# A change to a kernel

A Trainium2 kernel in raw Bass. Each change is traced through the code before it is run; then its result is given, and at the end why.

## The inputs

From the reference program:

~~~python
kernel_name = 'mk_perceiver_d1_seqx_r2_905a87'
~~~

The reference program's inputs, by name, type and shape:

~~~text
x: float32 [16, 128, 512]
ctx_1024: float32 [16, 2048, 512]
L0_xattn_w_cq: float32 [512]
L0_xattn_b_cq: float32 []
L0_xattn_w_c: float32 [512]
L0_xattn_b_c: float32 []
L0_xattn_w_q: float32 [512]
L0_xattn_b_q: float32 []
L0_xattn_W_l: float32 [512, 2048]
L0_xattn_b_l: float32 [512]
L0_attn_Wq: float32 [512, 512]
L0_attn_Wk: float32 [512, 512]
L0_attn_Wv: float32 [512, 512]
L0_ffn_Wg: float32 [512, 32]
L0_ffn_W1: float32 [32, 512, 256]
L0_ffn_W2: float32 [32, 256, 512]
L0_ffn_W3: float32 [32, 512, 256]
L0_ffn_Ws1: float32 [512, 512]
L0_ffn_Ws2: float32 [512, 512]
L0_ffn_Ws3: float32 [512, 512]
~~~

## The kernel

This version passes the check below. Parts that the changes do not touch are left out, as marked.

~~~python
from contextlib import ExitStack
import concourse.bass as bass
from concourse import mybir
ALU = mybir.AluOpType
ACT = mybir.ActivationFunctionType
AX = mybir.AxisListType
F32 = mybir.dt.float32
F32R = mybir.dt.float32r
I32 = mybir.dt.int32
U32 = mybir.dt.uint32
MAX_OVER_PARTITIONS = bass.bass_isa.ReduceOp.max
P = 128
B = 16
D = 512
KD = D // P
CTX = 2048
BANK = 512
EPS = 1e-5
class Tally:
    def __init__(self, sem, per, credit=0):
        self.sem, self.per, self.credit = sem, per, credit
    def value(self, batch, k):
        return batch * self.per + (self.credit + k)
def grant(eng, *tallies):
    for t in tallies:
        if t.credit:
            eng.sem_inc(t.sem, t.credit)
class Memory:
    def __init__(self, nc, stack, phase):
        self.nc, self.stack, self.phase = nc, stack, phase
    def sb(self, name, shape, dt=F32):
        return self.stack.enter_context(self.nc.sbuf_tensor(f"{self.phase}_{name}", shape, dt))
    def ps(self, name, shape):
        return self.stack.enter_context(self.nc.psum_tensor(f"{self.phase}_{name}", shape, F32))
    def sem(self, name):
        return self.stack.enter_context(self.nc.semaphore(f"{self.phase}_{name}"))
    def tally(self, name, per, credit=0):
        return Tally(self.sem(name), per, credit)
def product(nc, out, stationary, moving, first, last):
    (sh, sl), (mh, ml) = stationary, moving
    nc.tensor.matmul(out, sh, mh, start=first, stop=False)
    nc.tensor.matmul(out, sh, ml, start=False, stop=False)
    return nc.tensor.matmul(out, sl, mh, start=False, stop=last)
def cross_attention(nc, x, ctx_rows, ctx_cols, w_cq, w_c, w_q, b_cq, b_c, b_q, W_lT, b_l, ident_in, x1_out):
    QC = CTX // BANK
    RC = 8
    NJ = CTX // RC // P
    KH = KD // 2
    NU = 2 * QC
    UNIT = KH * BANK
# ... lines 51 to 56 stand in the diff
        wl_lo = m.sb("wl_lo", [P, KZ, D], F32R)
        ident = m.sb("ident", [P, P])
        ones = m.sb("ones", [P, P])
        w_c_rows = m.sb("w_c_rows", [P, D])
        b_l_rows = m.sb("b_l_rows", [P, D])
        w_cq_col = m.sb("w_cq_col", [P, KD])
        w_q_col = m.sb("w_q_col", [P, KD])
        biases = m.sb("biases", [P, 3])
        bias_sum = m.sb("bias_sum", [P, 1])
        raw = m.sb("raw", [P, RAW, UNIT])
        ctx_hi = m.sb("ctx_hi", [P, RING, 2, D], F32R)
        ctx_lo = m.sb("ctx_lo", [P, RING, 2, D], F32R)
        x_in = m.sb("x_in", [P, 2, D])
        x_bias = m.sb("x_bias", [P, D])
        c = m.sb("c", [P, D])
        stats = m.sb("stats", [P, 6])
        mean_var = m.sb("mean_var", [P, 2])
        eps_pow = m.sb("eps_pow", [P, 2])
        var_eps = m.sb("var_eps", [P, 1])
        rstd = m.sb("rstd", [P, 1])
        row_dot = m.sb("row_dot", [P, 1])
        cT = m.sb("cT", [P, D])
        cT_held = m.sb("cT_held", [P, D])
        cT_hi = m.sb("cT_hi", [P, D], F32R)
        cT_lo = m.sb("cT_lo", [P, D], F32R)
        cw = m.sb("cw", [P, D])
        cw_hi = m.sb("cw_hi", [P, D], F32R)
        cw_lo = m.sb("cw_lo", [P, D], F32R)
        chunk_max = m.sb("chunk_max", [P, QC])
        neg_max = m.sb("neg_max", [P, 1])
        probs = m.sb("probs", [P, CTX])
        chunk_sum = m.sb("chunk_sum", [P, QC])
        row_sum = m.sb("row_sum", [P, 1])
        row_inv = m.sb("row_inv", [P, 1])
        tok_max = m.sb("tok_max", [P, 1])
        all_max = m.sb("all_max", [P, 1])
        tok_exp = m.sb("tok_exp", [P, 1])
        tok_inv = m.sb("tok_inv", [P, 1])
        q2c = m.sb("q2c", [P, KD])
        probsT_hi = m.sb("probsT_hi", [P, 2, BANK], F32R)
        probsT_lo = m.sb("probsT_lo", [P, 2, BANK], F32R)
        cq2c = m.sb("cq2c", [P, D])
        cq2c_hi = m.sb("cq2c_hi", [P, D], F32R)
        cq2c_lo = m.sb("cq2c_lo", [P, D], F32R)
        c2q = m.sb("c2q", [P, D])
        c2qT_hi = m.sb("c2qT_hi", [P, D], F32R)
        c2qT_lo = m.sb("c2qT_lo", [P, D], F32R)
        cc2q, cc2q_hi, cc2q_lo = cq2c, cq2c_hi, cq2c_lo
        x1 = m.sb("x1", [P, D])
        scores = m.ps("scores", [P, QC, BANK])
        turn = [m.ps("turn0", [P, BANK]), m.ps("turn1", [P, BANK])]
        summed = m.ps("summed", [P, BANK])
        projected = m.ps("projected", [P, BANK])
        tok_sum_ps = scores[:, 0, 8:9]
        q2c_ps = scores[:, 0, 0:KD]
        const_landed = m.sem("const_landed")
        ones_done = m.sem("ones_done")
        bias_done = m.sem("bias_done")
        weight_landed = [m.sem(f"weight_landed{s}") for s in range(RAW)]
        weight_hi = m.sem("weight_hi")
        weight_lo = m.sem("weight_lo")
# ... lines 118 to 124 stand in the diff
        cT_done = m.tally("cT_done", 1)
        cw_done = m.tally("cw_done", KD)
        cT_hi_done = m.tally("cT_hi_done", 1)
        cT_lo_done = m.tally("cT_lo_done", 1)
        cw_hi_done = m.tally("cw_hi_done", 1)
        cw_lo_done = m.tally("cw_lo_done", 1)
        scored = m.tally("scored", QC, QC)
        max_done = m.tally("max_done", QC + 1)
        tok_max_done = m.tally("tok_max_done", 1)
        all_max_done = m.tally("all_max_done", 1)
        exp_done = m.tally("exp_done", QC)
        tok_exp_done = m.tally("tok_exp_done", 1)
        sum_steps = m.tally("sum_steps", 2, 1)
        probs_turned = m.tally("probs_turned", QC, 1)
        probsT_hi_done = m.tally("probsT_hi_done", QC)
        probsT_lo_done = m.tally("probsT_lo_done", QC, QC)
        q2c_summed = m.tally("q2c_summed", 1, 1)
        q2c_steps = m.tally("q2c_steps", 2 + KD)
        cq2c_hi_done = m.tally("cq2c_hi_done", 1)
        cq2c_lo_done = m.tally("cq2c_lo_done", 1)
        held = m.tally("held", 1)
        gathered = m.tally("gathered", QC, QC)
        c_projected = m.tally("c_projected", 2, 2)
        c2q_done = m.tally("c2q_done", 1, 1)
        c2q_turned = m.tally("c2q_turned", 1)
        c2qT_hi_done = m.tally("c2qT_hi_done", 1)
        c2qT_lo_done = m.tally("c2qT_lo_done", 1, 1)
        cc2q_done = m.tally("cc2q_done", 1, 1)
        cc2q_hi_done = m.tally("cc2q_hi_done", 1)
        cc2q_lo_done = m.tally("cc2q_lo_done", 1)
        z_done = m.tally("z_done", 1, 1)
        x1_done = m.tally("x1_done", 1, 1)
# ... lines 157 to 162 stand in the diff
            consts = [(ident[:], ident_in), (w_c_rows[:], w_c[None, :].to_broadcast([P, D])),
                      (b_l_rows[:], b_l[None, :].to_broadcast([P, D])),
                      (biases[:, 0:1], b_cq[None, :].to_broadcast([P, 1])),
                      (biases[:, 1:2], b_c[None, :].to_broadcast([P, 1])),
                      (biases[:, 2:3], b_q[None, :].to_broadcast([P, 1]))]
            for b in range(2):
                sp.dma_start(x_in[:, b, :], x[b]).then_inc(x_landed[b], 16)
            for dst, src in consts:
                sp.dma_start(dst, src).then_inc(const_landed, 16)
            sp.dma_start(w_cq_col[:], w_cq).then_inc(const_landed, 16)
            sp.dma_start(w_q_col[:], w_q).then_inc(const_landed, 16)
            def load_x(b, r):
                sp.wait_ge(x_bias_done.sem, x_bias_done.value(b, -1))
# ... lines 176 to 194 stand in the diff
                             W_lT[:, w * NJ:(w + 1) * NJ, :]).then_inc(weight_landed[w % RAW], 16)
            for h in range(NU):
                if h < RAW:
                    sp.wait_ge(weight_lo, KZ // NJ - RAW + h + 1)
                load_rows(0, h)
            load_cols(1, 0)
            load_cols(1, 1)
            load_cols(1, 2)
            load_cols(1, 3)
            def step(b, r, more):
                if more >= 1:
                    for u in range(RAW, NU):
                        load_cols(b + 1, u)
                    if more >= 2:
                        load_x(b + 2, r)
                    for h in range(NU):
                        load_rows(b + 1, h)
                if more >= 2:
                    load_cols(b + 2, 0)
                    load_cols(b + 2, 1)
                sp.wait_ge(x1_done.sem, x1_done.value(b, 1))
                sp.nop(nofuse=True)
                sp.dma_start(x1_out[b], x1[:]).then_inc(x1_stored.sem, 16)
                if more >= 2:
                    load_cols(b + 2, 2)
                    load_cols(b + 2, 3)
            with sp.Fori(0, B // 2 - 1) as i:
                for r in range(2):
                    step(i * 2 + r, r, 2)
            step(B - 2, 0, 1)
            step(B - 1, 1, 0)
            sp.wait_ge(x1_stored.sem, x1_stored.value(B - 1, 16))
        @block.gpsimd
        def _(pool):
            nc.gpsimd.memset(eps_pow[:, 0:1], EPS)
            nc.gpsimd.memset(eps_pow[:, 1:2], -0.5)
            nc.gpsimd.memset(ones[:], 1.0).then_inc(ones_done, 1)
            pool.wait_ge(ones_done, 1)
            def inverse_spread(b):
                pool.wait_ge(norm_steps.sem, norm_steps.value(b, 2))
                pool.nop(nofuse=True)
                nc.gpsimd.tensor_tensor(var_eps[:], mean_var[:, 1:2], eps_pow[:, 0:1], ALU.add).then_inc(rstd_steps.sem, 1)
                pool.wait_ge(rstd_steps.sem, rstd_steps.value(b, 1))
                pool.nop(nofuse=True)
                nc.gpsimd.tensor_tensor(rstd[:], var_eps[:], eps_pow[:, 1:2], ALU.pow).then_inc(rstd_steps.sem, 1)
            def token_maximum(b):
                pool.wait_ge(tok_max_done.sem, tok_max_done.value(b, 1))
                pool.nop(nofuse=True)
                nc.gpsimd.partition_all_reduce(all_max[:], tok_max[:], P, MAX_OVER_PARTITIONS).then_inc(all_max_done.sem, 1)
            def x_plus_bias(b, r, i):
                pool.wait_ge(x_landed[r], i * 16 + 16)
                pool.wait_ge(x1_done.sem, x1_done.value(b, 0))
                pool.nop(nofuse=True)
                nc.gpsimd.tensor_tensor(x_bias[:], x_in[:, r, :], b_l_rows[:], ALU.add).then_inc(x_bias_done.sem, 1)
            def hold(b):
                pool.wait_ge(cT_done.sem, cT_done.value(b, 1))
                pool.nop(nofuse=True)
                nc.gpsimd.tensor_copy(cT_held[:], cT[:]).then_inc(held.sem, 1)
            def token_part_low(b):
                pool.wait_ge(cq2c_hi_done.sem, cq2c_hi_done.value(b, 1))
                pool.nop(nofuse=True)
                nc.gpsimd.tensor_tensor(cq2c_lo[:], cq2c[:], cq2c_hi[:].bitcast(F32), ALU.subtract).then_inc(cq2c_lo_done.sem, 1)
            def normed_low(b):
# ... lines 258 to 269 stand in the diff
                    inverse_spread(b + 1)
# ... lines 271 to 276 stand in the diff
            step(B - 2, 0, B // 2 - 1, True)
            step(B - 1, 1, B // 2 - 1, False)
        @block.scalar
        def _(act):
            def high(out, src):
                return nc.scalar.activation(out, src, ACT.Copy)
            def cols_high(b, u):
                act.wait_ge(landed[u % RAW].sem, landed[u % RAW].value(b, 16 * (u // RAW + 1)))
                act.wait_ge(gathered.sem, gathered.value(b, u // 2 + 1 - QC))
                high(ctx_hi[:, u].rearrange("p j d -> p (j d)"), raw[:, u % RAW, :]).then_inc(hi_done.sem, 1)
            def rows_high(b, h):
                act.wait_ge(landed[h % RAW].sem, landed[h % RAW].value(b, 16 * ((NU + h) // RAW + 1)))
                act.wait_ge(scored.sem, scored.value(b, h // 2 + 1))
                high(ctx_hi[:, h].rearrange("p j d -> p (j d)"), raw[:, h % RAW, :]).then_inc(hi_done.sem, 1)
            def exps(b):
                act.wait_ge(max_done.sem, max_done.value(b, QC + 1))
                act.wait_ge(sum_steps.sem, sum_steps.value(b, 0))
                act.wait_ge(probs_turned.sem, probs_turned.value(b, 0))
                for q in range(QC):
                    nc.scalar.activation(probs[:, q * BANK:(q + 1) * BANK], scores[:, q, :], ACT.Exp,
                                         bias=neg_max[:], accum_out=chunk_sum[:, q:q + 1]).then_inc(exp_done.sem, 1)
            def probsT_high(b, g):
                act.wait_ge(probs_turned.sem, probs_turned.value(b, g + 1))
                act.wait_ge(gathered.sem, gathered.value(b, g - 1))
                high(probsT_hi[:, g % 2, :], turn[g % 2][:] if g < 3 else turn[0][:]).then_inc(probsT_hi_done.sem, 1)
            def token_exp(b):
                act.wait_ge(all_max_done.sem, all_max_done.value(b, 1))
                act.wait_ge(q2c_summed.sem, q2c_summed.value(b, 0))
                nc.scalar.activation(tok_exp[:], all_max[:], ACT.Exp, bias=tok_max[:], scale=-1.0).then_inc(tok_exp_done.sem, 1)
            def normed_turned(b):
                act.wait_ge(c_turned.sem, c_turned.value(b, 1))
                act.wait_ge(held.sem, held.value(b, 0))
                nc.scalar.activation(cT[:], turn[1][:], ACT.Copy).then_inc(cT_done.sem, 1)
            def normed_high(b):
                act.wait_ge(cT_done.sem, cT_done.value(b, 1))
                act.wait_ge(c_projected.sem, c_projected.value(b, -1))
                high(cT_hi[:], cT[:]).then_inc(cT_hi_done.sem, 1)
            def normed_weighted_high(b):
                act.wait_ge(cw_done.sem, cw_done.value(b, KD))
                act.wait_ge(scored.sem, scored.value(b, 0))
                high(cw_hi[:], cw[:]).then_inc(cw_hi_done.sem, 1)
            def weighted_out(b):
                act.wait_ge(gathered.sem, gathered.value(b, QC))
                act.wait_ge(sum_steps.sem, sum_steps.value(b, 2))
                nc.scalar.activation(c2q[:], summed[:], ACT.Copy, scale=row_inv[:]).then_inc(c2q_done.sem, 1)
            def weighted_high(b):
                act.wait_ge(c2q_turned.sem, c2q_turned.value(b, 1))
                act.wait_ge(z_done.sem, z_done.value(b, 0))
                high(c2qT_hi[:], turn[1][:]).then_inc(c2qT_hi_done.sem, 1)
            def weighted_product_high(b):
                act.wait_ge(cc2q_done.sem, cc2q_done.value(b, 1))
                high(cc2q_hi[:], cc2q[:]).then_inc(cc2q_hi_done.sem, 1)
            def weight_high_part(w):
                act.wait_ge(weight_landed[w % RAW], 16 * (w // RAW + 1))
                nc.scalar.activation(wl_hi[:, w * NJ:(w + 1) * NJ, :].rearrange("p j d -> p (j d)"),
                                     raw[:, w % RAW, :], ACT.Copy).then_inc(weight_hi, 1)
            def token_part_high(b):
                act.wait_ge(q2c_steps.sem, q2c_steps.value(b, 2 + KD))
                act.wait_ge(z_done.sem, z_done.value(b, 0))
                high(cq2c_hi[:], cq2c[:]).then_inc(cq2c_hi_done.sem, 1)
            grant(act, c2q_done)
            cols_high(0, 0)
            cols_high(0, 1)
            normed_turned(0)
            normed_high(0)
            normed_weighted_high(0)
            for u in range(2, NU):
                cols_high(0, u)
            for w in range(RAW + 1):
                weight_high_part(w)
            exps(0)
            token_exp(0)
            for w in range(RAW + 1, KZ // NJ):
                weight_high_part(w)
            for h in range(NU - 2):
                rows_high(0, h)
            def step(b, more):
                probsT_high(b, 0)
                probsT_high(b, 1)
                rows_high(b, NU - 2)
                rows_high(b, NU - 1)
                if more:
                    cols_high(b + 1, 0)
                    cols_high(b + 1, 1)
                probsT_high(b, 2)
                token_part_high(b)
                if more:
                    cols_high(b + 1, 2)
                    normed_turned(b + 1)
                    cols_high(b + 1, 3)
                    normed_high(b + 1)
                    normed_weighted_high(b + 1)
                probsT_high(b, 3)
                if more:
                    cols_high(b + 1, 4)
                    cols_high(b + 1, 5)
                weighted_out(b)
                if more:
                    cols_high(b + 1, 6)
                    cols_high(b + 1, 7)
                    rows_high(b + 1, 0)
                    rows_high(b + 1, 1)
                weighted_high(b)
                if more:
                    rows_high(b + 1, 2)
                weighted_product_high(b)
                if more:
                    for h in range(3, NU - 2):
                        rows_high(b + 1, h)
                    exps(b + 1)
                    token_exp(b + 1)
            with act.Fori(0, B - 1) as i:
                step(i, True)
            step(B - 1, False)
        @block.vector
        def _(dve):
            V = nc.vector
            def low(out, raw, hi):
                return V.tensor_tensor(out, raw, hi.bitcast(F32), ALU.subtract)
            def unit_low(slot, done):
                dve.wait_ge(hi_done.sem, done)
# ... lines 398 to 406 stand in the diff
                dve.wait_ge(norm_steps.sem, norm_steps.value(b, 1))
                dve.nop(nofuse=True)
                V.bn_aggr(mean_var[:], stats[:]).then_inc(norm_steps.sem, 1)
            def norm(b, r):
                dve.wait_ge(rstd_steps.sem, rstd_steps.value(b, 2))
                V.tensor_scalar(c[:], x_in[:, r, :], mean_var[:, 0:1], rstd[:], ALU.subtract, ALU.mult).then_inc(norm_steps.sem, 1)
                dve.wait_ge(norm_steps.sem, norm_steps.value(b, 3))
                V.tensor_tensor_reduce(out=cw[:], in0=c[:], in1=w_c_rows[:], scale=1.0, scalar=0.0,
                                       op0=ALU.mult, op1=ALU.add, accum_out=row_dot[:]).then_inc(norm_steps.sem, 1)
            def normed_weighted(b):
                dve.wait_ge(cT_done.sem, cT_done.value(b, 1))
                dve.wait_ge(norm_steps.sem, norm_steps.value(b, 4))
                for k in range(KD):
                    V.tensor_scalar(cw[:, k * P:(k + 1) * P], cT[:, k * P:(k + 1) * P], w_cq_col[:, k:k + 1],
                                    w_q_col[:, k:k + 1], ALU.mult, ALU.add).then_inc(cw_done.sem, 1)
            def normed_weighted_low(b):
                dve.wait_ge(cw_hi_done.sem, cw_hi_done.value(b, 1))
                low(cw_lo[:], cw[:], cw_hi[:]).then_inc(cw_lo_done.sem, 1)
            def chunk_maximum(b, q):
                dve.wait_ge(scored.sem, scored.value(b, q + 1))
                V.reduce_max(chunk_max[:, q:q + 1], scores[:, q, :], AX.X).then_inc(max_done.sem, 1)
            def row_maximum(b):
                dve.wait_ge(max_done.sem, max_done.value(b, QC))
                V.tensor_reduce(neg_max[:], chunk_max[:], AX.X, ALU.max, negate=True).then_inc(max_done.sem, 1)
                dve.wait_ge(max_done.sem, max_done.value(b, QC + 1))
                V.tensor_scalar(tok_max[:], row_dot[:], neg_max[:], bias_sum[:], ALU.subtract, ALU.add).then_inc(tok_max_done.sem, 1)
            def probsT_low(b, g):
                dve.wait_ge(probsT_hi_done.sem, probsT_hi_done.value(b, g + 1))
                low(probsT_lo[:, g % 2, :], turn[g % 2][:] if g < 3 else turn[0][:], probsT_hi[:, g % 2, :]).then_inc(probsT_lo_done.sem, 1)
            def sums(b):
                dve.wait_ge(exp_done.sem, exp_done.value(b, QC))
                V.reduce_sum(row_sum[:], chunk_sum[:], AX.X).then_inc(sum_steps.sem, 1)
                dve.wait_ge(sum_steps.sem, sum_steps.value(b, 1))
                dve.wait_ge(c2q_done.sem, c2q_done.value(b, 0))
                V.reciprocal(row_inv[:], row_sum[:]).then_inc(sum_steps.sem, 1)
            def token_part(b):
                dve.wait_ge(q2c_summed.sem, q2c_summed.value(b, 1))
                V.reciprocal(tok_inv[:], tok_sum_ps).then_inc(q2c_steps.sem, 1)
                dve.wait_ge(q2c_steps.sem, q2c_steps.value(b, 1))
                V.tensor_scalar(q2c[:], q2c_ps, tok_inv[:], None, ALU.mult).then_inc(q2c_steps.sem, 1)
                dve.wait_ge(q2c_steps.sem, q2c_steps.value(b, 2))
                for k in range(KD):
                    V.tensor_scalar(cq2c[:, k * P:(k + 1) * P], cT[:, k * P:(k + 1) * P], q2c[:, k:k + 1],
                                    None, ALU.mult).then_inc(q2c_steps.sem, 1)
            grant(dve, sum_steps, c2qT_lo_done, lo_done, probsT_lo_done, cc2q_done, x1_done)
            norm_moments(0, 0, 0)
            dve.wait_ge(const_landed, 16 * 8)
            V.reduce_sum(bias_sum[:], biases[:], AX.X).then_inc(bias_done, 1)
            dve.wait_ge(bias_done, 1)
            norm(0, 0)
            cols_low(0, 0)
            cols_low(0, 1)
            normed_weighted(0)
            normed_weighted_low(0)
            def weight_low_part(w):
                dve.wait_ge(weight_hi, w + 1)
                V.tensor_tensor(wl_lo[:, w * NJ:(w + 1) * NJ, :].rearrange("p j d -> p (j d)"), raw[:, w % RAW, :],
                                wl_hi[:, w * NJ:(w + 1) * NJ, :].rearrange("p j d -> p (j d)").bitcast(F32),
                                ALU.subtract).then_inc(weight_lo, 1)
            for u in range(2, NU):
                cols_low(0, u)
            for q in range(QC):
                chunk_maximum(0, q)
                if q < RAW // 2:
                    weight_low_part(2 * q)
                    weight_low_part(2 * q + 1)
            row_maximum(0)
            for w in range(RAW, KZ // NJ):
                weight_low_part(w)
            for h in range(NU - 2):
                rows_low(0, h)
            def result(b):
                dve.wait_ge(z_done.sem, z_done.value(b, 1))
                dve.wait_ge(x_bias_done.sem, x_bias_done.value(b, 1))
                dve.wait_ge(x1_stored.sem, x1_stored.value(b, 0))
                V.tensor_tensor(x1[:], projected[:], x_bias[:], ALU.add).then_inc(x1_done.sem, 1)
            def step(b, r, i, more):
                probsT_low(b, 0)
                probsT_low(b, 1)
                rows_low(b, NU - 2)
                rows_low(b, NU - 1)
                sums(b)
                if more:
                    norm_moments(b + 1, 1 - r, i + r)
                token_part(b)
                if more:
                    norm(b + 1, 1 - r)
                probsT_low(b, 2)
                if more:
                    cols_low(b + 1, 0)
                    cols_low(b + 1, 1)
                    cols_low(b + 1, 2)
                    normed_weighted(b + 1)
                    cols_low(b + 1, 3)
                    normed_weighted_low(b + 1)
                probsT_low(b, 3)
                if more:
                    for u in range(4, NU):
                        cols_low(b + 1, u)
                    chunk_maximum(b + 1, 0)
                    rows_low(b + 1, 0)
                    rows_low(b + 1, 1)
                    chunk_maximum(b + 1, 1)
                dve.wait_ge(held.sem, held.value(b, 1))
                dve.wait_ge(c2qT_hi_done.sem, c2qT_hi_done.value(b, 1))
                V.tensor_tensor(cc2q[:], turn[1][:], cT_held[:], ALU.mult).then_inc(cc2q_done.sem, 1)
                low(c2qT_lo[:], turn[1][:], c2qT_hi[:]).then_inc(c2qT_lo_done.sem, 1)
                if more:
                    rows_low(b + 1, 2)
                dve.wait_ge(cc2q_hi_done.sem, cc2q_hi_done.value(b, 1))
                low(cc2q_lo[:], cc2q[:], cc2q_hi[:]).then_inc(cc2q_lo_done.sem, 1)
                if more:
                    rows_low(b + 1, 3)
                    chunk_maximum(b + 1, 2)
                    rows_low(b + 1, 4)
                    chunk_maximum(b + 1, 3)
                    row_maximum(b + 1)
                    rows_low(b + 1, NU - 3)
                result(b)
            with dve.Fori(0, B // 2 - 1) as i:
                for r in range(2):
                    step(i * 2 + r, r, i, True)
            step(B - 2, 0, B // 2 - 1, True)
            step(B - 1, 1, B // 2 - 1, False)
        @block.tensor
        def _(pe):
            def turn_normed(b):
                pe.wait_ge(norm_steps.sem, norm_steps.value(b, 3))
                pe.wait_ge(probsT_lo_done.sem, probsT_lo_done.value(b, -2))
                for k in range(KD):
                    last = nc.tensor.transpose(turn[1][:, k * P:(k + 1) * P], c[:, k * P:(k + 1) * P], ident[:])
                last.then_inc(c_turned.sem, 1)
            def score(b, q):
# ... lines 540 to 546 stand in the diff
                last.then_inc(scored.sem, 1)
            def turn_probs(b, g):
                pe.wait_ge(exp_done.sem, exp_done.value(b, g + 1))
                if g == 0:
                    pe.wait_ge(probsT_lo_done.sem, probsT_lo_done.value(b, 0))
                elif g == 1:
                    pe.wait_ge(cc2q_done.sem, cc2q_done.value(b, 0))
                    pe.wait_ge(c2qT_lo_done.sem, c2qT_lo_done.value(b, 0))
                    pe.wait_ge(cT_done.sem, cT_done.value(b, 1))
                else:
                    pe.wait_ge(probsT_lo_done.sem, probsT_lo_done.value(b, g - 1 if g == 2 else 3))
                to = turn[g % 2] if g < 3 else turn[0]
                for t in range(4):
                    h, j = 2 * g + t // NJ, t % NJ
                    last = nc.tensor.transpose(to[:, t * P:(t + 1) * P],
                                               probs[:, h * NJ * P + j:(h + 1) * NJ * P:NJ], ident[:])
# ... lines 563 to 569 stand in the diff
                    h, j = 2 * g + t // NJ, t % NJ
                    last = product(nc, summed[:], (probsT_hi[:, g % 2, t * P:(t + 1) * P], probsT_lo[:, g % 2, t * P:(t + 1) * P]),
                                   (ctx_hi[:, h, j, :], ctx_lo[:, h, j, :]), g == 0 and t == 0, g == QC - 1 and t == 3)
                last.then_inc(gathered.sem, 1)
            def project(part, hi, lo, first, last):
                for k in range(KD):
                    ks = slice(k * P, (k + 1) * P)
                    z = part * KD + k
                    made = product(nc, projected[:], (hi[:, ks], lo[:, ks]), (wl_hi[:, z, :], wl_lo[:, z, :]),
                                   first and k == 0, last and k == KD - 1)
                return made
            def sum_tokens(b):
                pe.wait_ge(tok_exp_done.sem, tok_exp_done.value(b, 1))
                pe.wait_ge(exp_done.sem, exp_done.value(b, QC))
                nc.tensor.matmul(tok_sum_ps, ones[:], tok_exp[:], start=True, stop=True)
                for k in range(KD):
                    last = nc.tensor.matmul(q2c_ps[:, k:k + 1], c[:, k * P:(k + 1) * P], tok_exp[:], start=True, stop=True)
                last.then_inc(q2c_summed.sem, 1)
            grant(pe, probs_turned, q2c_summed, scored, gathered, c_projected, z_done)
            pe.wait_ge(const_landed, 16 * 8)
            pe.wait_ge(ones_done, 1)
            turn_normed(0)
            pe.wait_ge(cw_lo_done.sem, cw_lo_done.value(0, 1))
            for q in range(QC):
                score(0, q)
            def step(b, more):
                turn_probs(b, 0)
                turn_probs(b, 1)
                pe.wait_ge(x1_done.sem, x1_done.value(b, 0))
                pe.wait_ge(cT_lo_done.sem, cT_lo_done.value(b, 1))
                pe.wait_ge(weight_lo, KZ // NJ)
                project(0, cT_hi, cT_lo, True, False).then_inc(c_projected.sem, 1)
                gather(b, 0)
                sum_tokens(b)
                turn_probs(b, 2)
                gather(b, 1)
                if more:
                    turn_normed(b + 1)
                gather(b, 2)
                turn_probs(b, 3)
                pe.wait_ge(cq2c_lo_done.sem, cq2c_lo_done.value(b, 1))
                project(3, cq2c_hi, cq2c_lo, False, False).then_inc(c_projected.sem, 1)
                gather(b, 3)
                if more:
                    pe.wait_ge(cw_lo_done.sem, cw_lo_done.value(b + 1, 1))
                    pe.wait_ge(q2c_steps.sem, q2c_steps.value(b, 2))
                    score(b + 1, 0)
                    score(b + 1, 1)
                pe.wait_ge(c2q_done.sem, c2q_done.value(b, 1))
                if more:
                    pe.wait_ge(cT_done.sem, cT_done.value(b + 1, 1))
                for k in range(KD):
                    last = nc.tensor.transpose(turn[1][:, k * P:(k + 1) * P], c2q[:, k * P:(k + 1) * P], ident[:])
                last.then_inc(c2q_turned.sem, 1)
                if more:
                    score(b + 1, 2)
                    score(b + 1, 3)
                pe.wait_ge(c2qT_lo_done.sem, c2qT_lo_done.value(b, 1))
                project(1, c2qT_hi, c2qT_lo, False, False)
                pe.wait_ge(cc2q_lo_done.sem, cc2q_lo_done.value(b, 1))
                project(2, cc2q_hi, cc2q_lo, False, True).then_inc(z_done.sem, 1)
            with pe.Fori(0, B - 1) as i:
                step(i, True)
            step(B - 1, False)
H = 16
HD = D // H
E = 32
TOPK = 4
CAP = 1024
G = 4
NG = B // G
PAIRS = 2 * P
NBLOCKS = (B * P * TOPK + E * (PAIRS - 1)) // PAIRS
RING = 4
TURNS = -(-NBLOCKS // RING)
ALWAYS = TOPK * CAP // PAIRS
NONE = E * CAP
ROWS = NONE + PAIRS
def self_attention_and_routing(nc, x1_in, W_qkT, W_vT, W_g, W_s13, W_s2, ident_in, before_in, normed_out, acc_out,
                               token_of_slot, y_rows, pair_rank, pair_expert, pair_weight, expert_count):
# ... lines 650 to 655 left out
    with ExitStack() as stack:
# ... lines 657 to 664 left out
        before = m.sb("before", [P, P])
# ... lines 666 to 705 left out
        slot = m.sb("slot", [P, G * TOPK])
# ... lines 707 to 780 left out
        def _(sp):
            grant(sp, normed_stored[0], normed_stored[1], acc_stored[0], acc_stored[1])
# ... lines 783 to 812 left out
        def _(pool):
# ... lines 814 to 822 left out
            grant(pool, scatter_over)
            pool.wait_ge(setup, 1)
            def inverse_spread(g, n):
                pool.wait_ge(norm_steps.sem, norm_steps.value(g, 3 * n + 2))
                pool.nop(nofuse=True)
                nc.gpsimd.tensor_tensor(var_eps[:], mean_var[:, 1:2], eps_pow[:, 0:1], ALU.add).then_inc(rstd_steps.sem, 1)
                pool.wait_ge(rstd_steps.sem, rstd_steps.value(g, 2 * n + 1))
                pool.nop(nofuse=True)
                nc.gpsimd.tensor_tensor(rstd[:], var_eps[:], eps_pow[:, 1:2], ALU.pow).then_inc(rstd_steps.sem, 1)
            def zero_k(g):
                pool.wait_ge(down_done.sem, down_done.value(g, 0))
                pool.nop(nofuse=True)
                for t in (k_hi, k_lo):
                    nc.gpsimd.memset(t[:].bitcast(F32), 0.0).then_inc(k_zeroed.sem, 1)
            def k_low(g, j):
                for r in range(2):
                    pool.wait_ge(qk_hi_done.sem, qk_hi_done.value(g, 5 * j + r + 1))
                    pool.nop(nofuse=True)
                    nc.gpsimd.tensor_tensor(k_block(k_lo, r), k_raw(j, r), k_block(k_hi, r).bitcast(F32), ALU.subtract).then_inc(k_lo_done.sem, 1)
                    pool.wait_ge(k_lo_done.sem, k_lo_done.value(g, 2 * j + r + 1))
                    pool.nop(nofuse=True)
# ... lines 844 to 846 left out
            def step(g, more):
# ... lines 848 to 859 left out
                pool.nop(nofuse=True)
# ... lines 861 to 867 left out
                pool.nop(nofuse=True)
# ... lines 869 to 873 left out
        def _(act):
            def copy(out, src):
                return nc.scalar.activation(out, src, ACT.Copy)
            grant(act, probsT_read, hT_hi_done, x_moved)
# ... lines 878 to 973 left out
        def _(dve):
            V = nc.vector
            grant(dve, xnT_lo_done, h_steps, route_steps, hT_lo_done, acc_done, mix_steps)
            def low(out, raw, hi):
                return V.tensor_tensor(out, raw, hi.bitcast(F32), ALU.subtract)
            def norm(g, n, x=x):
# ... lines 980 to 986 left out
                dve.nop(nofuse=True)
# ... lines 988 to 992 left out
                V.tensor_scalar(xn[:, 2 * (n // G) + j % 2, :], x[:, j, :], mean_var[:, 0:1], rstd[:], ALU.subtract, ALU.mult)\
# ... lines 994 to 999 left out
            def maximum_and_shift(g, j):
# ... lines 1001 to 1003 left out
                def shift(c):
# ... lines 1005 to 1009 left out
                    V.tensor_tensor(probs[:, heads, :], S[:, c, :].rearrange("p (r n) -> p r n", n=P),
                                    head_max[:, heads].unsqueeze(2).to_broadcast([P, 4, P]), ALU.subtract).then_inc(shift_done.sem, 1)
# ... lines 1012 to 1055 left out
            def choose(g):
# ... lines 1057 to 1060 left out
                dve.nop(nofuse=True)
# ... lines 1062 to 1064 left out
                dve.nop(nofuse=True)
# ... lines 1066 to 1069 left out
                V.tensor_tensor(shifted[:], logits[:], top[:, :, 0:1].to_broadcast([P, G, E]), ALU.subtract).then_inc(route_steps.sem, 1)
                V.tensor_tensor(top_shifted[:], top[:, :, 0:TOPK], top[:, :, 0:1].to_broadcast([P, G, TOPK]), ALU.subtract).then_inc(route_steps.sem, 1)
# ... lines 1072 to 1076 left out
            def place(g):
# ... lines 1078 to 1097 left out
                V.tensor_tensor(slot[:], rank[:], base[:], ALU.add).then_inc(route_steps.sem, 1)
# ... lines 1099 to 1101 left out
                V.tensor_tensor(scatter_to[:], slot[:], kept[:], ALU.add).then_inc(route_steps.sem, 1)
# ... lines 1103 to 1175 left out
        def _(pe):
            grant(pe, up_done, scored, mixed_done, down_done, turned, probs_turned, logits_done)
# ... lines 1178 to 1236 left out
            def turn_logits(g):
                pe.wait_ge(logitsT_read.sem, logitsT_read.value(g, 1))
                pe.nop(nofuse=True)
# ... lines 1240 to 1321 left out
def experts(nc, normed, token_of_slot, W_expert, expert_count, pair_rank, pair_expert, gather_rows,
# ... lines 1323 to 1328 left out
    with ExitStack() as stack:
# ... lines 1330 to 1345 left out
        before = m.sb("before", [P, P])
# ... lines 1347 to 1395 left out
        def loop(eng, step):
            used = eng.value_load(table[0:1, 2 * TABLE:2 * TABLE + 1], min_val=1, max_val=NBLOCKS)
            with eng.Fori(0, TURNS) as i:
                with eng.If(i * RING < used):
# ... lines 1400 to 1403 left out
        def _(sp):
            grant(sp, *stored)
# ... lines 1406 to 1408 left out
            def fetch_pairs(j, u):
                row = sp.value_load(table[0:1, bass.ds(j, 1)], min_val=0, max_val=ROWS - PAIRS)
                sp.wait_ge(turned.sem, turned.value(j, T - T * RING))
                sp.nop(nofuse=True)
                sp.dma_start(pair_token[:, u, :], token_of_slot[bass.ds(row, PAIRS), :].rearrange("(p t) one -> p (t one)", t=T)
                             ).then_inc(pairs_landed[u].sem, 16)
            def fetch_weights(j, u):
                expert = sp.value_load(table[0:1, bass.ds(j + TABLE, 1)], min_val=0, max_val=E - 1)
                sp.wait_ge(w2_lo_done.sem, w2_lo_done.value(j, 1 - RING))
                sp.nop(nofuse=True)
                sp.dma_start(w_raw[:, u, :], W_expert[bass.ds(expert, 1)].rearrange("one p n -> p (one n)")).then_inc(weights_landed[u].sem, 16)
            def store(j, u):
                sp.wait_ge(y_done.sem, y_done.value(j, T))
                sp.nop(nofuse=True)
# ... lines 1423 to 1436 left out
            for u in range(RING):
                sp.wait_ge(stored[u].sem, stored[u].value(turns, 0))
                sp.nop(nofuse=True)
                sp.wait_ge(weights_landed[u].sem, weights_landed[u].value(turns, 16 if u < RING - 1 else 0))
                sp.nop(nofuse=True)
                sp.wait_ge(gathered[u].sem, gathered[u].value(turns, 16 * T))
                sp.nop(nofuse=True)
        @block.gpsimd
        def _(pool):
# ... lines 1446 to 1452 left out
            def gather(u, landed):
                pool.wait_ge(pairs_landed[u].sem, landed)
                pool.nop(nofuse=True)
# ... lines 1456 to 1466 left out
        def _(act):
            grant(act, y_done)
# ... lines 1469 to 1510 left out
        def _(dve):
            V = nc.vector
            grant(dve, xT_lo_done, w2_lo_done, h_steps)
# ... lines 1514 to 1553 left out
            def low(out, raw, hi):
                return V.tensor_tensor(out, raw, hi.bitcast(F32), ALU.subtract)
# ... lines 1556 to 1595 left out
        def _(pe):
            grant(pe, turned, up_done, down_done)
# ... lines 1598 to 1643 left out
def combine(nc, acc_in, y_rows, gather_rows, pair_weight, out):
    SLOTS = 4
    with ExitStack() as stack:
# ... lines 1647 to 1658 left out
        def _(sp):
            for s in range(SLOTS):
                sp.dma_start(acc[:, s, :], acc_in[s]).then_inc(acc_landed[s].sem, 16)
            def step(b, s, i, more):
                sp.wait_ge(sum_steps.sem, sum_steps.value(b, TOPK))
                sp.nop(nofuse=True)
                sp.dma_start(out[b], acc[:, s, :]).then_inc(stored[s].sem, 16)
                if more:
                    sp.wait_ge(stored[s].sem, stored[s].value(i, 16))
                    sp.nop(nofuse=True)
# ... lines 1669 to 1674 left out
            for s in range(SLOTS):
                sp.wait_ge(stored[s].sem, stored[s].value(B // SLOTS - 1, 16))
                sp.nop(nofuse=True)
        @block.gpsimd
        def _(pool):
            with pool.Fori(0, B // SLOTS) as i:
                for s in range(SLOTS):
                    pool.wait_ge(rows_done.sem, rows_done.value(i * SLOTS + s, 1))
                    pool.nop(nofuse=True)
# ... lines 1684 to 1772 left out
~~~

## The check

Each version is built for the chip and then run in the instruction-level simulator with its race detector on. The run must end, and the outputs must be finite and agree with the reference within bounds. A version can fail by a data race, a semaphore race, a deadlock, NaN or inf, wrong values, a read of memory that it has not written, or a refusal by the build. The simulator fills memory that was never written with NaN and refuses most reads of bytes that still belong to an earlier tile. The race detector takes semaphore waits and drains, with what follows from them, as order. Queue order serves between TensorE's matmuls and transposes, except in the row-tile case below; on another engine it does not order a compute instruction's write after an earlier compute instruction's read, whatever the distance. It also counts as data races, when nothing orders them, two engines on one PSUM bank and 32-partition quadrant, reads included; two matmuls from different row tiles of one tiling mode into one bank and quadrant; and two Pool instructions in which different Q7 cores both read or both write the same 16 partitions, the cores being counted from each operand's start partition. A wait on an engine's compute instruction covers its earlier compute instructions. Most reads of SBUF or PSUM bytes last written under another tensor's name are refused, padding included.

## Change 1, to the kernel above

~~~diff
--- before.py
+++ after.py
@@ -51,6 +51,7 @@
     RAW = 4
     RING = 8
     KZ = 4 * KD
+    POOL_UNITS = (5, 9, 12)
     with ExitStack() as stack:
         m = Memory(nc, stack, "xa")
         wl_hi = m.sb("wl_hi", [P, KZ, D], F32R)
@@ -118,7 +119,8 @@
         x_landed = [m.sem("x_landed0"), m.sem("x_landed1")]
         landed = [m.tally(f"landed{s}", 16 * 2 * NU // RAW) for s in range(RAW)]
         hi_done = m.tally("hi_done", 2 * NU)
-        lo_done = m.tally("lo_done", 2 * NU, RAW)
+        lo_done = m.tally("lo_done", 2 * NU - len(POOL_UNITS), RAW)
+        pool_lo_done = m.tally("pool_lo_done", len(POOL_UNITS), len(POOL_UNITS))
         norm_steps = m.tally("norm_steps", 4)
         rstd_steps = m.tally("rstd_steps", 2)
         c_turned = m.tally("c_turned", 1)
@@ -157,6 +159,15 @@
         x_bias_done = m.tally("x_bias_done", 1, 1)
         x1_stored = m.tally("x1_stored", 16, 1)
         block = stack.enter_context(nc.Block())
+        def wait_low(eng, b, n):
+            back = n < 0
+            n = n + 2 * NU if back else n
+            of_pool = sum(p <= n for p in POOL_UNITS)
+            of_dve = n + 1 - of_pool
+            if n in POOL_UNITS:
+                eng.wait_ge(pool_lo_done.sem, pool_lo_done.value(b, of_pool - (len(POOL_UNITS) if back else 0)))
+            else:
+                eng.wait_ge(lo_done.sem, lo_done.value(b, of_dve - (lo_done.per if back else 0)))
         @block.sync
         def _(sp):
             grant(sp, x1_stored)
@@ -176,19 +187,19 @@
                 sp.nop(nofuse=True)
                 sp.dma_start(x_in[:, r, :], x[b]).then_inc(x_landed[r], 16)
             def load_cols(b, u):
-                sp.wait_ge(lo_done.sem, lo_done.value(b, u - RAW + 1))
+                wait_low(sp, b, u - RAW)
                 sp.nop(nofuse=True)
                 sp.dma_start(raw[:, u % RAW, :], ctx_cols[b, u // 2, :, (u % 2) * UNIT:(u % 2 + 1) * UNIT]
                              ).then_inc(landed[u % RAW].sem, 16)
             def load_rows(b, h):
-                sp.wait_ge(lo_done.sem, lo_done.value(b, NU + h - RAW + 1))
+                wait_low(sp, b, NU + h - RAW)
                 sp.nop(nofuse=True)
                 sp.dma_start(raw[:, h % RAW, :], ctx_rows[b, h]).then_inc(landed[h % RAW].sem, 16)
             for u in range(NU):
                 load_cols(0, u)
             for w in range(KZ // NJ):
                 if w < RAW:
-                    sp.wait_ge(lo_done.sem, lo_done.value(0, NU - RAW + w + 1))
+                    wait_low(sp, 0, NU - RAW + w)
                 else:
                     sp.wait_ge(weight_lo, w - RAW + 1)
                 sp.dma_start(raw[:, w % RAW, :].rearrange("p (j d) -> p j d", j=NJ),
@@ -258,12 +269,24 @@
                 pool.wait_ge(cT_hi_done.sem, cT_hi_done.value(b, 1))
                 pool.nop(nofuse=True)
                 nc.gpsimd.tensor_tensor(cT_lo[:], cT[:], cT_hi[:].bitcast(F32), ALU.subtract).then_inc(cT_lo_done.sem, 1)
-            grant(pool, x_bias_done)
+            def unit_low(b, n):
+                slot = n % NU
+                pool.wait_ge(hi_done.sem, hi_done.value(b, n + 1))
+                pool.nop(nofuse=True)
+                nc.gpsimd.tensor_tensor(ctx_lo[:, slot].rearrange("p j d -> p (j d)"), raw[:, slot % RAW, :],
+                                        ctx_hi[:, slot].rearrange("p j d -> p (j d)").bitcast(F32), ALU.subtract).then_inc(pool_lo_done.sem, 1)
+            grant(pool, x_bias_done, pool_lo_done)
             inverse_spread(0)
             pool.wait_ge(const_landed, 16 * 8)
             normed_low(0)
+            for n in POOL_UNITS:
+                if n < NU:
+                    unit_low(0, n)
+            token_maximum(0)
+            for n in POOL_UNITS:
+                if n >= NU:
+                    unit_low(0, n)
             def step(b, r, i, more):
-                token_maximum(b)
                 x_plus_bias(b, r, i)
                 hold(b)
                 if more:
@@ -271,6 +294,9 @@
                 token_part_low(b)
                 if more:
                     normed_low(b + 1)
+                    for n in POOL_UNITS:
+                        unit_low(b + 1, n)
+                    token_maximum(b + 1)
             with pool.Fori(0, B // 2 - 1) as i:
                 for r in range(2):
                     step(i * 2 + r, r, i, True)
@@ -398,9 +424,11 @@
                 low(ctx_lo[:, slot].rearrange("p j d -> p (j d)"), raw[:, slot % RAW, :],
                     ctx_hi[:, slot].rearrange("p j d -> p (j d)")).then_inc(lo_done.sem, 1)
             def cols_low(b, u):
-                unit_low(u, hi_done.value(b, u + 1))
+                if u not in POOL_UNITS:
+                    unit_low(u, hi_done.value(b, u + 1))
             def rows_low(b, h):
-                unit_low(h, hi_done.value(b, NU + h + 1))
+                if NU + h not in POOL_UNITS:
+                    unit_low(h, hi_done.value(b, NU + h + 1))
             def norm_moments(b, r, i):
                 dve.wait_ge(x_landed[r], i * 16 + 16)
                 V.bn_stats(stats[:], x_in[:, r, :]).then_inc(norm_steps.sem, 1)
@@ -540,7 +568,7 @@
                 for k in range(KD):
                     u = 2 * q + k // KH
                     if k % KH == 0:
-                        pe.wait_ge(lo_done.sem, lo_done.value(b, u + 1))
+                        wait_low(pe, b, u)
                     ks = slice(k * P, (k + 1) * P)
                     last = product(nc, scores[:, q, :], (cw_hi[:, ks], cw_lo[:, ks]),
                                    (ctx_hi[:, u, k % KH, :], ctx_lo[:, u, k % KH, :]), k == 0, k == KD - 1)
@@ -563,7 +591,8 @@
                 last.then_inc(probs_turned.sem, 1)
             def gather(b, g):
                 pe.wait_ge(probsT_lo_done.sem, probsT_lo_done.value(b, g + 1))
-                pe.wait_ge(lo_done.sem, lo_done.value(b, NU + 2 * g + 2))
+                wait_low(pe, b, NU + 2 * g)
+                wait_low(pe, b, NU + 2 * g + 1)
                 if g == 0:
                     pe.wait_ge(c2q_done.sem, c2q_done.value(b, 0))
                 for t in range(4):
~~~

### Trace

1. The hunks in order.
 - Hunk 1 adds `POOL_UNITS = (5, 9, 12)`.
 - Hunk 2 sets `lo_done` to per 13, credit 4, and adds `pool_lo_done` with per 3, credit 3.
 - Hunk 3 adds `wait_low`, which picks one of the two semaphores for unit n.
 - Hunk 4 moves the SP waits before `raw` loads to `wait_low`.
 - Hunk 5 adds Pool's `unit_low` (reads `raw` and `ctx_hi`, writes `ctx_lo`), its grant, and the batch-0 calls.
 - Hunk 6 adds Pool's calls for b+1 and moves `token_maximum`.
 - Hunk 7 makes DVE skip those three units.
 - Hunks 8 and 9 move the PE waits in `score` and `gather` to `wait_low`.

2. Constants: QC=4, NJ=2, KH=2, NU=8, UNIT=1024, RAW=4, RING=8, KZ=16. Units 0..7 are columns and 8..15 are rows, so unit 5 is column slot 5, unit 9 is row slot 1 and unit 12 is row slot 4. DVE keeps 13 units a batch and Pool has 3, matching both `per` values.

3. Does `wait_low` count right?
 - Forward: n=4 gives of_dve 5, and DVE's fifth unit is 4. n=5 gives `pool_lo_done` 3+1=4 in batch 0. n=6 gives of_dve 6, and DVE's order 0,1,2,3,4,6 agrees. n=9 is Pool's second, n=12 its third, and n=15 gives 13.
 - Backward for `load_cols(0, u)`: n=-4 becomes 12, Pool value 3, met by the grant. n=-3 becomes 13, value 4+11-13=2. n=-1 becomes 15, value 4.
 - In batch 1, n=-4 asks for 3+3=6, exactly the increment of unit 12 of batch 0. n=-3 asks for 13+4-2=15, DVE's eleventh, which is unit 13.
 - A middle batch only adds 13b or 3b. The last batch tops out at 212 and 51. The counts hold.

4. Can different increments meet one wait? Engine increments of `pool_lo_done` come only from Pool's `unit_low`. The credit comes from `grant(pool, x_bias_done, pool_lo_done)`, earlier on that queue. DVE alone increments `lo_done`, its grant first. Each semaphore has one producer in program order.

5. `raw` slots: can a DMA overwrite a slot Pool still reads? Load n waits for unit n-4, in the same slot.
 - `load_rows(b, 1)` waits for unit 5, `load_rows(b, 5)` for 9, and `load_cols(b+1, 0)` for 12.
 - Weight 1 waits for unit 5, and weights 0, 2 and 3 for 4, 6 and 7. Rows 0..3 of batch 0 also wait on `weight_lo` 5..8.
 - ScalarE's read of the slot precedes the low part through `hi_done.value(b, n + 1)`. No load relies on the old cumulative count.

6. `ctx_lo` now has writers on two engines, DVE and Pool, and `ctx_hi` is now read by Pool too.
 - Slot 5: Pool writes column unit 5 and DVE row unit 13. DVE waits for `hi_done` 14, whose `rows_high(b, 5)` waits for `scored` 3. `score(b, 2)` has waited `wait_low(pe, b, 5)`. That orders both the new low write and ScalarE's overwrite of `ctx_hi`.
 - Slot 1: Pool's unit 9 follows `rows_high(b, 1)`, which waits for `scored` 1, after unit 1. The next `cols_high(b+1, 1)` waits for `gather(b, 0)`, which waits for units 8 and 9.
 - Slot 4: `rows_high(b, 4)` waits for `scored` 3, and `cols_high(b+1, 4)` for three gathers, with unit 12 waited in `gather(b, 2)`.
 - Pool's unit 5 of b+1 comes after `cols_high(b+1, 5)`, which also waits for three gathers, so row unit 13 has been consumed.

7. Does PE read every low part it needs? In `score`, k=0 waits for unit 2q and k=2 for unit 2q+1. `gather` waits for both units of its pair, so splitting the counter leaves neither half uncovered.

8. Batch-0 progress. Pool does `inverse_spread(0)`, `normed_low(0)`, unit 5, `token_maximum(0)`, then units 9 and 12. Unit 5 needs `cols_high(0, 5)`, whose load needs unit 1 on DVE. `score(0, 2)` needs unit 5, then `row_maximum(0)` gives `tok_max_done`. `token_exp(0)` needs Pool's maximum before ScalarE reaches any row. Would unit 9 before the maximum block it? The two loops split at NU place the maximum first. Weight 1 waits for unit 5, which needs no weight.

9. Steady progress, step b. Pool runs `x_plus_bias(b)`, `hold(b)`, `inverse_spread(b+1)`, `token_part_low(b)`, `normed_low(b+1)`, units 5, 9, 12, `token_maximum(b+1)`.
 - PE's `project(3)` needs `cq2c_lo`, which Pool issues before any unit. ScalarE's columns 6 and 7 need `gather(b, 3)`, which follows.
 - Unit 9 needs `rows_high(b+1, 1)`, which needs `score(b+1, 0)`, with units 0 and 1 from DVE.
 - Unit 12 needs `rows_high(b+1, 4)`, after `weighted_product_high(b)`. That needs `cc2q_done` from DVE, which needs `held(b)`, given earlier by Pool.
 - DVE's `rows_low(b+1, 5)` needs load 5, hence Pool's unit 9; unit 9 does not wait on `result(b)`.
 - `token_exp(b+1)` needs the maximum after unit 12; ScalarE issues row 4 before `exps(b+1)`. DVE's `row_maximum(b+1)` precedes `result(b)`.
 - Pool's next `x_plus_bias(b+1)` waits for `x1_done` of b, reached by DVE without the later Pool work. No cycle appears.

10. Last trips. `step(B-2, ..., True)` does units and maximum for batch 15; `step(B-1, ..., False)` does none. SP's last loads are for batch 15. `token_maximum` runs 16 times, once for 0 and fifteen inside steps.

11. Other order that might have leaned on moved lines. `all_max` is rewritten after `tok_max_done(b+1)`, which follows DVE's wait on `q2c_summed(b)`, itself after `tok_exp_done(b)`. `cT_held` is still rewritten only after `x_plus_bias(b)` has waited for the previous `x1_done`. `cT` is rewritten after `held`, which covers Pool's earlier `normed_low`.

12. Legality. Pool's operands are SBUF `[P, 1024]` tensors starting at partition 0, and the Trainium skill's rule against GpSimd in PSUM is not touched. The F32R output with a bitcast F32 input matches the form of `cT_lo`. Consecutive Pool instructions do not synchronise the Q7 cores, as the skill warns, but `partition_all_reduce` reads `tok_max`, which DVE wrote and a semaphore guards, not `ctx_lo`. Port contention costs time only. Space grows by one semaphore.

13. Weighing: no fault stands. The riskiest access is Pool's write of `ctx_lo` slot 1 between two DVE writes of that slot, closed by the `scored` wait in `rows_high` on the earlier side, and by `wait_low(pe, b, NU + 2 * g + 1)` and the `gathered` wait in `cols_high` on the later one. The forecast is a pass.

Verdict before the run: it passes the check (chance of passing: 92 in 100).

### Result

The version passed the check. It also gave the right result on a Trainium2 chip.

## Why change 1 passed

A near version deadlocked:

~~~text
DeadlockException: Deadlock detected!
simulate(): machine quiescent with 36 timeline(s) still parked — deadlock:
  core 0 I-1024: parked on SemWait { wait: SyncWait { sync_type: semaphore, id: 107, ant_name: Some("xa_weight_hi"), wait_mode: sem_ge_imm, wait_value: Some(6), wait_reg: None }, receive_overhead_ns: 7 }
  core 0 I-109: parked on SemWait { wait: SyncWait { sync_type: semaphore, id: 108, ant_name: Some("xa_weight_lo"), wait_mode: sem_ge_imm, wait_value: Some(6), wait_reg: None }, receive_overhead_ns: 0 }
[cut]
~~~

From that version to this one:

~~~diff
--- before.py
+++ after.py
@@ -281,7 +281,11 @@
             normed_low(0)
             for n in POOL_UNITS:
-                unit_low(0, n)
+                if n < NU:
+                    unit_low(0, n)
+            token_maximum(0)
+            for n in POOL_UNITS:
+                if n >= NU:
+                    unit_low(0, n)
             def step(b, r, i, more):
-                token_maximum(b)
                 x_plus_bias(b, r, i)
                 hold(b)
@@ -293,4 +297,5 @@
                     for n in POOL_UNITS:
                         unit_low(b + 1, n)
+                    token_maximum(b + 1)
             with pool.Fori(0, B // 2 - 1) as i:
                 for r in range(2):
~~~

The place closest to breaking is Pool's start-up order in batch 0. ScalarE runs weight parts 0 to 4, `exps(0)`, `token_exp(0)`, weight parts 5 to 7, and only then `rows_high(0, h)`. `token_exp` waits for `all_max_done`, which only Pool's `token_maximum(0)` raises. Unit 9 waits for `hi_done` 10, which needs `rows_high(0, 1)`.

In this version `if n < NU` lets Pool do only unit 5 first. `token_maximum(0)` then follows, and units 9 and 12 come after it.

The near version ran units 5, 9 and 12 before its first step, where `token_maximum(b)` stood. Pool then waited for a row that ScalarE could reach only after Pool's own maximum.

The message fits. With ScalarE stopped at `token_exp(0)`, `weight_hi` stands at 5, and the wait for 6 is `weight_low_part(5)`, so I-1024 is likely on VectorE. Five low parts leave `weight_lo` at 5, and the wait for 6 is SP's wait on `KZ // NJ - RAW + h + 1` before `load_rows(0, 1)`, with 8 - 4 + 1 + 1 = 6. The printed part names neither Pool nor ScalarE.

In later batches the maximum follows unit 12 in both versions. That is safe because ScalarE issues row 4 of the next batch before its `exps`. The rule, that each queue waits in its own order, comes from the code.

The trace in hindsight. The forecast was right. Step 8 decided it: it asked whether unit 9 before the maximum would block and found the maximum placed first by the two loops split at NU. The near version's run confirms that this order is needed. Step 9 adds why units 9 and 12 may precede the maximum in later batches. The simulator pass bears out steps 5 to 7 about `raw` and `ctx_lo` as far as the race detector sees them, and the chip run gave the right result.

To carry over. When work moves onto a queue that also feeds another engine, trace the start-up batch separately from the loop, because that engine may order its instructions differently there: here ScalarE puts `token_exp(0)` before every row, but row 4 before `token_exp(b + 1)`.
